# A change to a kernel

A Trainium2 kernel in raw Bass. Each change is traced through the code before it is run; then its result is given, and at the end why.

## The inputs

From the reference program:

~~~python
kernel_name = 'mk_seq_preln_d1_jaxref_r2_c3e78d'
~~~

The reference program's inputs, by name, type and shape:

~~~text
L0_attn_x: float32 [2, 8192, 512]
L0_attn_Wq: float32 [512, 512]
L0_attn_bq: float32 [512]
L0_attn_Wk: float32 [512, 512]
L0_attn_bk: float32 [512]
L0_attn_Wv: float32 [512, 512]
L0_attn_bv: float32 [512]
L0_attn_Wg1: float32 [512, 16]
L0_attn_bg1: float32 [16]
L0_attn_Wg2: float32 [16, 512]
L0_attn_bg2: float32 [512]
L0_ffn_router_w: float32 [64, 512]
L0_ffn_w_gate: float32 [64, 512, 384]
L0_ffn_w_up: float32 [64, 512, 384]
L0_ffn_w_down: float32 [64, 384, 512]
L0_ffn_ws_gate_up: float32 [512, 768]
L0_ffn_ws_down: float32 [384, 512]
~~~

## The kernel

This version passes the check below. Parts that the changes do not touch are left out, as marked.

~~~python
import math
from contextlib import ExitStack
import concourse.bass as bass
from concourse import mybir
ACT = mybir.ActivationFunctionType
ALU = mybir.AluOpType
AX = mybir.AxisListType
f32, f32r, bf16, i32 = mybir.dt.float32, mybir.dt.float32r, mybir.dt.bfloat16, mybir.dt.int32
P = 128
DIM = 512
KC = DIM // P
H, D = 16, 32
C = 64
HC = C // 2
# ... lines 15 to 17 left out
NTOK = BATCH * LEN
TB = 256
NT = TB // P
NCH = TB // C
NBLK = NTOK // TB
E, TOPK, CAP = 64, 8, 256
F = 384
# ... lines 25 to 29 left out
SCALE = 1.0 / math.sqrt(D)
# ... lines 31 to 33 left out
WPART = KC * F
# ... lines 35 to 44 left out
        self.sem, self.n, self.early = sem, n, early
    def after(self, block, k):
        return self.early + self.n * block + k + 1
class Turn:
    def __init__(self, pair, odd):
        self.pair, self.odd = pair, odd
    def value(self, event, k=None, back=0):
        k = event.n - 1 if k is None else k
        return self.pair * (2 * event.n) + event.after(self.odd - back, k)
    def next(self, n=1):
        return Turn(self.pair, self.odd + n)
    @property
    def buf(self):
        return self.odd % 2
# ... lines 59 to 70 left out
def apart(engine, done):
    engine.sem_inc(done, 1)
def phase_tokens(nc, x_rows, Wq, bq, Wk, bk, Wv, bv, Wg1, bg1, Wg2, bg2, router_w, ws_gate_up,
                 ws_down, out_rows, norm_rows, table_dram):
    ctx = ExitStack()
    with ctx:
        def sb(name, shape, dt=f32):
            return ctx.enter_context(nc.sbuf_tensor(name, shape, dt))
        def sem(name):
            return ctx.enter_context(nc.semaphore(name))
        ident = sb("ident", [P, P])
        causal = sb("causal", [P, C])
        decay_mask = sb("decay_mask", [P, P])
        seg_start = sb("seg_start", [P, TB])
        before = sb("before", [P, P], bf16)
# ... lines 86 to 88 left out
        keep = sb("keep", [P, NBLK + 1])
        wq, wk, wv = ([sb(f"{n}{i}", [P, KC, DIM], f32r) for i in "hl"] for n in ("wq", "wk", "wv"))
        wsgu = [sb(f"wsgu{i}", [P, KC, 2 * F], f32r) for i in "hl"]
        wsd = [sb(f"wsd{i}", [P, FC, DIM], f32r) for i in "hl"]
        wg1 = [sb(f"wg1{i}", [P, KC, GP], f32r) for i in "hl"]
# ... lines 94 to 99 stand in the diff
        b1h = sb("b1h", [GP, 1])
        b2 = sb("b2", [P, KC])
        b2h = sb("b2h", [P, KC])
        nowhere = sb("nowhere", [P, SLOTS // P], i32)
        X = [sb(f"X{i}", [P, NT, DIM]) for i in range(2)]
# ... lines 105 to 109 left out
        XN = sb("XN", [P, NT, DIM])
        XT = [sb(f"XT{i}", [P, KC, TB], f32r) for i in "hl"]
# ... lines 112 to 114 left out
        AL = sb("AL", [P, KC, TB])
        EX = sb("EX", [P, KC, TB])
        QT = [sb(f"QT{i}", [P, KC, TB]) for i in range(2)]
        KT = [sb(f"KT{i}", [P, KC, TB]) for i in range(2)]
        QD = sb("QD", [P, KC, TB])
# ... lines 120 to 134 stand in the diff
        X2 = sb("X2", [P, NT, DIM])
        st2 = sb("st2", [P, NT, 6])
# ... lines 137 to 143 left out
        PB = sb("PB", [P, NT, E])
# ... lines 145 to 147 left out
        RP = sb("RP", [P, NT, E])
# ... lines 149 to 158 left out
        toki = sb("toki", [P, NT], i32)
        TG = sb("TG", [P, TB])
# ... lines 161 to 169 stand in the diff
        consts_done = sem("consts_done")
        gate_clear = sem("gate_clear")
        weights_in = sem("weights_in")
        table_clear = sem("table_clear")
        rw_turned = sem("rw_turned")
        rw_ready = sem("rw_ready")
# ... lines 176 to 188 stand in the diff
        slots_used = event("slots_used")
        var1_ready = event("var1_ready")
# ... lines 191 to 195 left out
        xl_ready = event("xl_ready", 2)
# ... lines 197 to 202 left out
        q_filled = event("q_filled", 2)
        q_ready = event("q_ready", 4)
        k_filled = event("k_filled", 2)
        k_ready = event("k_ready", 4)
# ... lines 207 to 210 left out
        qd_ready = event("qd_ready")
        kd_ready = event("kd_ready")
        v_filled = event("v_filled", 2)
        v_ready = event("v_ready", 2)
        ktok_filled = event("ktok_filled", 2)
        ktok_ready = event("ktok_ready", 2)
# ... lines 217 to 233 stand in the diff
        x2_ready = event("x2_ready", 2)
        var2_ready = event("var2_ready", 2)
# ... lines 236 to 238 left out
        x2h_ready = event("x2h_ready", 2)
        x2l_ready = event("x2l_ready", 2)
# ... lines 241 to 258 left out
        READ = {"DK": (dk_used, 0), "G1": (g1_tanh, 1),
                "Qa": (q_ready, 1), "Qb": (q_ready, 3), "G2a": (th_ready, 1), "G2b": (th_ready, 3),
                "Ka": (k_ready, 1), "Kb": (k_ready, 3), "ATr0": (x2_ready, 0), "ATr1": (x2_ready, 1),
                "V0": (v_ready, 0), "V1": (v_ready, 1), "KTok0": (ktok_ready, 0), "KTok1": (ktok_ready, 1),
# ... lines 263 to 275 stand in the diff
            rows = src.rearrange("(c p) n -> p c n", p=P)
            for i, (high, low) in enumerate(zip(pieces_of(w[0], chunks, width), pieces_of(w[1], chunks, width))):
                st = stages[len(staged)]
                st = (st[:, :, :].rearrange("p a b -> p (a b)")[:, 0:chunks * TB].rearrange("p (c n) -> p c n", c=chunks))
                staged.append((st, high, low, rows[:, :, i * TB:(i + 1) * TB]))
        wg1_f = XR[:, 1, 0:KC * GP].rearrange("p (c n) -> p c n", c=KC)
        rw = XR[0:E, 0, 0:DIM]
# ... lines 283 to 290 stand in the diff
            def load_x(t):
                sp.dma_start(X[t.buf][:, :, :], x_rows[t.pair * 2 + t.odd, :, :, :]).then_inc(x_loaded.sem, 16)
            sp.wait_ge(begun, 1)
            load_x(Turn(0, 0))
            for (dst, _, _, src), come in zip(staged[:-1], piece_in):
                sp.dma_start(dst, src).then_inc(come, 16)
            sp.wait_ge(gate_clear, 1)
            sp.dma_start(wg1_f[:, :, 0:GH], Wg1.rearrange("(c p) n -> p c n", p=P)).then_inc(weights_in, 16)
            sp.dma_start(wg2[0:GH, :], Wg2).then_inc(weights_in, 16)
            sp.dma_start(rw, router_w).then_inc(weights_in, 16)
            for dst, src in ((bq4, bq), (bk4, bk), (b2, bg2)):
                sp.dma_start(dst[:, :], src.rearrange("(c p) -> p c", p=P)).then_inc(weights_in, 16)
# ... lines 303 to 315 stand in the diff
                sp.wait_ge(x2_ready.sem, t.value(x2_ready))
                if last:
# ... lines 318 to 324 stand in the diff
                sp.dma_start(out_rows[t.pair * 2 + t.odd, :, :, :], X2[:, :, :]).then_inc(out_stored.sem, 16)
            with sp.Fori(0, NBLK // 2 - 1) as pair:
                for odd in range(2):
                    turn(Turn(pair, odd), False)
            end = NBLK // 2 - 1
# ... lines 330 to 336 stand in the diff
        def _(pool):
            links = [0]
            def link(ins):
                links[0] += 1
                ins.then_inc(pool_chain, 1)
                pool.wait_ge(pool_chain, links[0])
# ... lines 343 to 352 left out
            link(nc.gpsimd.memset(causal[:, :], 0.0))
            for h in range(2):
# ... lines 355 to 361 stand in the diff
                                             fill=0.0, base=0, pattern=[[0, 2], [1, C]], channel_multiplier=-1))
            link(nc.gpsimd.memset(before[:, :], 1.0))
# ... lines 364 to 383 left out
            def bc(ap, n):
                return ap.unsqueeze(2).to_broadcast([ap.shape[0], ap.shape[1], n])
            def decayed_q(t):
                pool.wait_ge(q_ready.sem, t.value(q_ready))
                pool.wait_ge(inverted.sem, t.value(inverted))
                pool.wait_ge(ot_filled.sem, t.value(ot_filled, back=1))
                apart(pool, pool_apart)
                nc.gpsimd.tensor_tensor(QD[:, :, :], QT[t.buf][:, :, :], EX[:, :, :], ALU.mult).then_inc(qd_half.sem, 1)
                pool.wait_ge(qd_half.sem, t.value(qd_half))
                apart(pool, pool_apart)
                first = QD[:, :, :].rearrange("p c (n s) -> p (c n) s", s=C)[:, :, 0:HC]
                r = AL[:, :, :].rearrange("p c (n s) -> p (c n) s", s=C)[:, :, HC - 1]
                nc.gpsimd.tensor_tensor(first, first, bc(r, HC), ALU.mult).then_inc(qd_ready.sem, 1)
# ... lines 397 to 403 stand in the diff
                pool.wait_ge(kd_half.sem, t.value(kd_half))
                apart(pool, pool_apart)
                first = KD[:, :, :].rearrange("p c (n s) -> p (c n) s", s=C)[:, :, 0:HC]
                m = FS[t.buf][:, :, :, 0].rearrange("p c n -> p (c n)")
                nc.gpsimd.tensor_tensor(first, first, bc(m, HC), ALU.mult).then_inc(kd_ready.sem, 1)
# ... lines 409 to 434 left out
        def _(act):
            def normalise(t):
                act.wait_ge(shift1_ready.sem, t.value(shift1_ready))
                act.wait_ge(xt_filled.sem, t.value(xt_filled, back=1))
                for k in range(NT):
                    ins = nc.scalar.activation(XN[:, k, :], X[t.buf][:, k, :], ACT.Identity, bias=sh1[:, k:k + 1],
                                               scale=rs1[:, k:k + 1])
                ins.then_inc(xn_ready.sem, 1)
            def xt_evac(t):
# ... lines 444 to 450 stand in the diff
                act.wait_ge(s1_ready.sem, t.value(s1_ready, back=1))
                nc.scalar.activation(t1[:, :], bank_of("G1")[0:GP, 0:TB], ACT.Tanh, bias=b1h[:, :], scale=0.5).then_inc(g1_tanh.sem, 1)
                nc.scalar.activation(z1[:, :], bank_of("G1")[0:GP, 0:TB], ACT.Identity, bias=b1[:, :], scale=1.0).then_inc(g1_tanh.sem, 1)
            def gate2(t, k):
                act.wait_ge(g2_filled.sem, t.value(g2_filled, k))
                if k == 0:
                    act.wait_ge(kd_ready.sem, t.value(kd_ready, back=1))
                for m in (2 * k, 2 * k + 1):
                    nc.scalar.activation(AL[:, m, :], bank_of("G2a" if k == 0 else "G2b")[:, (m % 2) * TB:(m % 2 + 1) * TB],
                                         ACT.Tanh, bias=b2h[:, m:m + 1], scale=0.25).then_inc(th_ready.sem, 1)
# ... lines 461 to 478 stand in the diff
                    act.wait_ge(at_filled.sem, t.value(at_filled, back=1))
                nc.scalar.activation(OTs[u // 2][:, 2 * (u % 2):2 * (u % 2) + 2, :],
                                     ot_bank[:, 0:2 * P].rearrange("p (a b) -> p a b", a=2),
                                     ACT.Copy).then_inc(ot_evac.sem, 1)
            def x2t(t):
                act.wait_ge(v_filled.sem, t.next().value(v_filled))
                for k in range(2):
                    act.wait_ge(x2t_filled.sem, t.value(x2t_filled, k))
                    nc.scalar.activation(XT[0][:, 2 * k:2 * k + 2, :], bank_of("X2Ta" if k == 0 else "X2Tb")[:, :]
                                         .rearrange("p (a b) -> p a b", a=2), ACT.Copy).then_inc(x2h_ready.sem, 1)
            def hidden_high(t, m):
# ... lines 490 to 492 left out
                nc.scalar.activation(HT[0][:, m, :], WG[:, :], ACT.Copy).then_inc(hh_ready.sem, 1)
# ... lines 494 to 497 left out
            def router_exp(t):
                act.wait_ge(logits_shifted.sem, t.value(logits_shifted))
                nc.scalar.activation(PB[:, :, :], LG[:, :, :], ACT.Exp).then_inc(router_exped.sem, 1)
            def gu(t, m):
# ... lines 502 to 506 left out
                nc.scalar.activation(TG[:, :], bank_of(f"GU{m}")[:, 0:TB], ACT.Tanh, scale=0.5).then_inc(gu_tanh.sem, 1)
            for i, (piece, high, _, _) in enumerate(staged):
# ... lines 509 to 512 left out
                    act.wait_ge(rw_turned, 1)
                nc.scalar.activation(high, piece, ACT.Copy).then_inc(w_high, 1)
# ... lines 515 to 525 stand in the diff
            xt_evac(t)
            gate1(t)
# ... lines 528 to 573 left out
        def _(pe):
            seen = []
            def take(job, t, jobs):
                at = jobs.index(job)
# ... lines 578 to 644 left out
            def state_updates(t, odd, jobs=JOBS):
                o = t if jobs is PROJECT else t.next()
                pe.wait_ge(ktok_ready.sem, o.value(ktok_ready))
                pe.wait_ge(v_ready.sem, o.value(v_ready))
# ... lines 649 to 654 left out
                rows = slice(C * odd, C * odd + C)
                for c in range(odd, NCH, 2):
                    for h in range(H):
                        g, r = divmod(h, 4)
                        col = (c * KC + g) * D
                        last = nc.tensor.matmul(b[D * r:D * r + D, col:col + D],
# ... lines 661 to 706 stand in the diff
                if u == 0:
                    pe.wait_ge(xl_ready.sem, t.next().value(xl_ready, 1))
                for hp in range(4):
                    last = nc.tensor.transpose(pt_bank[:, hp * P:(hp + 1) * P],
                                               PR[u % 2][:, 2 * hp:2 * hp + 2, :].rearrange("p a b -> p (a b)"), ident[:, :])
                last.then_inc(pt_filled.sem, 1)
# ... lines 713 to 748 stand in the diff
                for g in range(KC):
                    last = nc.tensor.transpose(b[:, g * P:(g + 1) * P], OTs[tile][:, g, :], ident[:, :])
# ... lines 751 to 802 left out
            pe.wait_ge(consts_done, 1)
            pe.wait_ge(weights_in, 16 * WEIGHT_DMAS)
# ... lines 805 to 811 stand in the diff
                xt(first, k)
            gate1(first, PROJECT)
            project(first, 0, wq, q_filled, ("Qa", "Qb"), PROJECT)
            for k in range(2):
                gate2(first, k, PROJECT)
            project(first, 1, wq, q_filled, ("Qa", "Qb"), PROJECT)
# ... lines 818 to 823 left out
            pe.wait_ge(v_ready.sem, first.value(v_ready))
            pe.wait_ge(ktok_ready.sem, first.value(ktok_ready))
            for odd in range(2):
                state_updates(first, odd, PROJECT)
            for k in range(2):
                xt(first.next(), k)
# ... lines 830 to 858 stand in the diff
                    values(t, 0, chunks=(2, 3))
# ... lines 860 to 882 left out
                    down(t, 1, (1, 2))
# ... lines 884 to 890 stand in the diff
                links[0] += 1
                t = links[1]
                dve.wait_ge(dve_chain, links[0] if t is None else t.pair * (2 * LINKS) + (START + t.odd * LINKS + links[0]))
            v = nc.vector
            def bc(ap, n):
                return ap.unsqueeze(2).to_broadcast([ap.shape[0], ap.shape[1], n])
            def mid(ap, n):
                return ap.unsqueeze(1).to_broadcast([ap.shape[0], n, ap.shape[1]])
            def segs(ap):
                return ap.rearrange("p c (s t) -> p (c s) t", t=HC)
            def norm1(t):
                dve.wait_ge(x_loaded.sem, t.value(x_loaded))
                for k in range(NT):
                    ins = v.bn_stats(st1[:, k, :], X[t.buf][:, k, :])
                link(ins)
                apart(dve, dve_apart)
                for k in range(NT):
                    ins = v.bn_aggr(mv1[:, k, :], st1[:, k, :])
# ... lines 909 to 918 left out
            def decays(t):
                dve.wait_ge(al_ready.sem, t.value(al_ready))
                dve.wait_ge(qd_ready.sem, t.value(qd_ready, back=1))
                v.memset(segs(EX[:, :, :])[:, :, 0:1], 0.0)
                link(v.tensor_copy(segs(EX[:, :, :])[:, :, 1:HC], segs(AL[:, :, :])[:, :, 0:HC - 1]))
                for m in range(KC):
                    ins = v.tensor_tensor_scan(EX[:, m, :], EX[:, m, :], seg_start[:, :], 0.0, ALU.mult, ALU.add)
                link(ins)
                link(v.tensor_tensor(AL[:, :, :], EX[:, :, :], AL[:, :, :], ALU.mult))
            def products(t):
                v.tensor_copy(FS[t.buf][:, :, :, :].rearrange("p c n a -> p (c n a)"),
                              segs(AL[:, :, :])[:, :, HC - 1]).then_inc(fs_ready.sem, 1)
                dve.wait_ge(fs_ready.sem, t.value(fs_ready))
            def inverse(t, m):
                ins = v.reciprocal(AL[:, m, :], AL[:, m, :])
                if m == KC - 1:
                    ins.then_inc(inverted.sem, 1)
                else:
                    link(ins)
            def values(t, k):
                dve.wait_ge(v_filled.sem, t.value(v_filled, k))
# ... lines 940 to 946 stand in the diff
                dve.wait_ge(ot_filled.sem, t.value(ot_filled, back=1))
                for c in chunks:
                    mid_f, end_f = FS[t.buf][:, :, c, 0], FS[t.buf][:, :, c, 1]
                    if c == 0:
                        ins = v.scalar_tensor_tensor(R[:, c, :, :], S[:, :, :], keep[:, bass.ds(t.pair * 2 + t.odd, 1)],
                                                     bc(mid_f, D), ALU.mult, ALU.mult)
                    else:
                        ins = v.tensor_tensor(R[:, c, :, :], S[:, :, :], bc(mid_f, D), ALU.mult)
                    ins.then_inc(r_ready.sem, 1)
                    dve.wait_ge(r_ready.sem, t.value(r_ready, c))
                    dk = bank_of("DK")[:, c * P:(c + 1) * P].rearrange("p (g e) -> p g e", g=KC)
                    ins = v.tensor_tensor(U[:, :, :], R[:, c, :, :], dk, ALU.add)
                    if c == NCH - 1:
                        ins.then_inc(dk_used.sem, 1)
                        dve.wait_ge(dk_used.sem, t.value(dk_used))
                    else:
# ... lines 963 to 987 stand in the diff
                if u >= 2:
                    dve.wait_ge(ot_filled.sem, t.value(ot_filled, u - 2))
                else:
                    dve.wait_ge(ot_filled.sem, t.value(ot_filled, back=1))
                v.tensor_tensor(WT[u % 2][:, :, :], pt_bank[:, :].rearrange("p (n k) -> p n k", k=P), AM[u % 2][:, :, :],
                                ALU.add).then_inc(w_ready.sem, 1)
            def residual(t, k):
# ... lines 995 to 997 left out
                v.tensor_tensor(X2[:, k, :], bank_of(f"ATr{k}")[:, :], X[t.buf][:, k, :], ALU.add).then_inc(x2_ready.sem, 1)
# ... lines 999 to 1015 left out
            def route_b(t):
# ... lines 1017 to 1021 left out
                for k in range(NT):
                    ins = v.max(top[:, k, :], PB[:, k, :])
                link(ins)
                apart(dve, dve_apart)
                for k in range(NT):
                    ins = v.match_replace(RP[:, k, :], top[:, k, :], PB[:, k, :], -1.0)
# ... lines 1028 to 1035 left out
            def route_c(t):
# ... lines 1037 to 1047 left out
                for k in range(NT):
                    ins = v.max(key8[:, k, :], T1[:, k, :])
# ... lines 1050 to 1052 left out
                v.tensor_scalar(slot8[:, :, :], key8[:, :, :], -1.0, float(NOWHERE), ALU.mult, ALU.add).then_inc(slots_ready.sem, 1)
                dve.wait_ge(slots_ready.sem, t.value(slots_ready))
                link(v.tensor_scalar(tokf[:, :], tokf[:, :], float(TB), None, ALU.add))
# ... lines 1056 to 1069 stand in the diff
                b = bank_of(f"GU{m}")
                link(v.scalar_tensor_tensor(WG[:, :], TG[:, :], 1.0, b[:, 0:TB], ALU.add, ALU.mult))
                v.scalar_tensor_tensor(WG[:, :], WG[:, :], 0.5, b[:, TB:2 * TB], ALU.mult, ALU.mult).then_inc(gu_ready.sem, 1)
            def hidden_low(t, m):
# ... lines 1074 to 1076 left out
                    dve.wait_ge(dn_filled.sem, t.value(dn_filled, back=1))
                v.tensor_tensor(HT[1][:, m, :], WG[:, :], HT[0][:, m, :].bitcast(f32), ALU.subtract).then_inc(hl_ready.sem, 1)
# ... lines 1079 to 1085 stand in the diff
            dve.wait_ge(consts_made, 1)
            for i, (piece, high, low, _) in enumerate(staged):
# ... lines 1088 to 1090 left out
                v.tensor_tensor(low, piece, high.bitcast(f32), ALU.subtract).then_inc(w_low, 1)
            dve.wait_ge(weights_in, 16 * WEIGHT_DMAS)
            dve.wait_ge(rw_ready, 1)
            v.tensor_tensor(rwT[1][:, :, :], bank[0][:, 0:KC * E].rearrange("p (a b) -> p a b", a=KC),
                            rwT[0][:, :, :].bitcast(f32), ALU.subtract).then_inc(w_low, 1)
# ... lines 1096 to 1111 left out
            with dve.Fori(0, NBLK // 2) as pair:
                for odd in range(2):
                    t = Turn(pair, odd)
                    n = t.next()
# ... lines 1116 to 1133 stand in the diff
                    softmax_b(t, 3)
                    norm2(t, 0)
                    weights(t, 3)
                    inverse(n, 1)
# ... lines 1138 to 1159 left out
def phase_experts(nc, w_gate, w_up, w_down, out_flat, norm_dram, table_dram):
    ctx = ExitStack()
    with ctx:
        def sb(name, shape, dt=f32):
            return ctx.enter_context(nc.sbuf_tensor(name, shape, dt))
        def sem(name):
            return ctx.enter_context(nc.semaphore(name))
# ... lines 1167 to 1183 left out
        bank = [ctx.enter_context(nc.psum_tensor(f"ebank{i}", [P, 512], f32)) for i in range(7)]
        TURN, HID, DOWN = (0, 1), (2, 3, 4), (5, 6)
        primed = []
        def event(name, n=1):
            primed.append(Event(sem(name), n, n))
            return primed[-1]
        ident_made = sem("ident_made")
        table_in = sem("table_in")
        pool_apart = sem("pool_apart2")
# ... lines 1193 to 1203 left out
        xl_ready = event("xl_ready", 2)
# ... lines 1205 to 1215 left out
        def _(sp):
# ... lines 1217 to 1235 left out
        def _(pool):
# ... lines 1237 to 1289 left out
        def _(act):
# ... lines 1291 to 1323 left out
        def _(pe):
# ... lines 1325 to 1333 left out
            with pe.Fori(0, E // 2) as pair:
                for odd in range(2):
# ... lines 1336 to 1338 left out
                    for m in range(FC):
                        pe.wait_ge(hf_ready.sem, t.value(hf_ready, m, back=1))
                        for a in range(2):
                            for c in range(KC):
                                at = a * WPART + c * F + m * P
# ... lines 1344 to 1350 left out
                    for m, k in ((0, 0), (1, 0), (0, 1), (1, 1), (2, 0), (2, 1)):
# ... lines 1352 to 1355 left out
                        at = 2 * WPART + m * DIM
# ... lines 1357 to 1363 left out
        def _(dve):
# ... lines 1365 to 1380 left out
            def xl(t):
                for k in range(ST):
                    dve.wait_ge(xh_ready.sem, t.value(xh_ready, k))
                    part = slice(k * P, (k + 1) * P)
# ... lines 1385 to 1439 left out
~~~

## The check

Each version is built for the chip and then run in the instruction-level simulator with its race detector on. The run must end, and the outputs must be finite and agree with the reference within bounds. A version can fail by a data race, a semaphore race, a deadlock, NaN or inf, wrong values, a read of memory that it has not written, or a refusal by the build. The simulator fills memory that was never written with NaN and refuses most reads of bytes that still belong to an earlier tile.

## Change 1, to the kernel above

~~~diff
--- before.py
+++ after.py
@@ -94,6 +94,7 @@
         wg2 = sb("wg2", [GP, DIM])
         rwT = [sb(f"rwT{i}", [P, KC, E], f32r) for i in "hl"]
         bq4 = sb("bq4", [P, KC])
+        bq4s = sb("bq4s", [P, KC])
         bk4 = sb("bk4", [P, KC])
         bvb = sb("bvb", [P, DIM])
         b1 = sb("b1", [GP, 1])
@@ -120,15 +121,14 @@
         KD = sb("KD", [P, KC, TB])
         FS = [sb(f"FS{i}", [P, KC, NCH, 2]) for i in range(2)]
         V = sb("V", [P, NT, DIM])
-        V2 = sb("V2", [P, NT, DIM])
         KTok = sb("KTok", [P, NT, DIM])
         S = sb("S", [P, KC, D])
         U = sb("U", [P, KC, D])
         R = sb("R", [P, NCH, KC, D])
-        MX = sb("MX", [P, 8])
+        MX = [sb(f"MX{i}", [P, 8]) for i in range(2)]
         PR = [sb(f"PR{i}", [P, 8, C]) for i in range(2)]
-        SU = sb("SU", [P, 8])
-        RU = sb("RU", [P, 8])
+        SU = [sb(f"SU{i}", [P, 8]) for i in range(2)]
+        RU = [sb(f"RU{i}", [P, 8]) for i in range(2)]
         AM = [sb(f"AM{i}", [P, 4, P]) for i in range(2)]
         WT = [sb(f"WT{i}", [P, 4, P]) for i in range(2)]
         OTs = [sb(f"OTs{i}", [P, KC, P]) for i in range(2)]
@@ -161,9 +161,8 @@
         WG = sb("WG", [P, TB])
         HT = [sb(f"HT{i}", [P, FC, TB], f32r) for i in "hl"]
         bank = [ctx.enter_context(nc.psum_tensor(f"bank{i}", [P, 512], f32)) for i in range(GB)]
-        s_bank = ctx.enter_context(nc.psum_tensor("s_bank", [P, 512], f32))
+        sa = ctx.enter_context(nc.psum_tensor("sa", [P, 2, 512], f32))
         pt_bank = ctx.enter_context(nc.psum_tensor("pt_bank", [P, 512], f32))
-        a_bank = ctx.enter_context(nc.psum_tensor("a_bank", [P, 512], f32))
         ot_bank = ctx.enter_context(nc.psum_tensor("ot_bank", [P, 512], f32))
         begun = sem("begun")
         consts_made = sem("consts_made")
@@ -176,13 +175,12 @@
         w_high = sem("w_high")
         w_low = sem("w_low")
         pool_chain = sem("pool_chain")
-        pe_apart, dve_apart, pool_apart, sp_apart = (sem(f"{e}_apart") for e in ("pe", "dve", "pool", "sp"))
+        pe_apart, dve_apart, pool_apart = (sem(f"{e}_apart") for e in ("pe", "dve", "pool"))
         primed = []
         def event(name, n=1):
             primed.append(Event(sem(name), n, n))
             return primed[-1]
         x_loaded = event("x_loaded", 16)
-        v_swapped = event("v_swapped", 32)
         rows_stored = event("rows_stored", 16)
         out_stored = event("out_stored", 16)
         scattered = Event(sem("scattered"), 16 * TOPK * NT, 0)
@@ -217,17 +215,15 @@
         dk_filled = event("dk_filled", 2)
         r_ready = event("r_ready", 4)
         dk_used = event("dk_used")
-        s_rows = event("s_rows", 12)
-        a_rows = event("a_rows", 12)
-        s_filled = event("s_filled", 4)
-        s_masked = event("s_masked", 4)
-        a_filled = event("a_filled", 4)
+        a_first = event("a_first", 4)
+        scored = event("scored", 4)
         a_masked = event("a_masked", 4)
-        shifted = event("shifted", 4)
+        max_ready = event("max_ready", 4)
         exped = event("exped", 4)
         p_ready = event("p_ready", 4)
         pt_filled = event("pt_filled", 4)
         w_ready = event("w_ready", 4)
+        o_first = event("o_first", 4)
         ot_filled = event("ot_filled", 4)
         ot_evac = event("ot_evac", 4)
         at_filled = event("at_filled", 2)
@@ -263,13 +259,14 @@
                 "X2Ta": (x2l_ready, 0), "X2Tb": (x2l_ready, 1), "RL": (lt_ready, 0),
                 "RLT": (logits_shifted, 0), "GU0": (gu_ready, 0),
                 "GU1": (gu_ready, 1), "GU2": (gu_ready, 2), "DN0": (out_ready, 0), "DN1": (out_ready, 1)}
-        XT_BANK = (s_bank, pt_bank)
+        XT_BANK = (sa[:, 0, :], pt_bank[:, :])
+        S_COLS, A_COLS = slice(0, 4 * C), slice(4 * C, 8 * C)
         POS_COLS = slice(2 * P, 2 * P + 3 * E)
         def bank_of(job):
             return bank[BANK_OF[job]]
         def pieces_of(w, chunks, width):
             return [w[:, 0:chunks, i:i + TB] for i in range(0, width, TB)]
-        stages = [QT[0], QT[1], KT[0], KT[1], QD, KD, V, V2, KTok, AL, EX]
+        stages = [QT[0], QT[1], KT[0], KT[1], QD, KD, V, X2, KTok, AL, EX]
         staged = []
         for w, src, chunks, width in ((wq, Wq, KC, DIM), (wk, Wk, KC, DIM), (wv, Wv, KC, DIM),
                                       (wsgu, ws_gate_up, KC, 2 * F), (wsd, ws_down, FC, DIM)):
@@ -283,8 +280,6 @@
         staged.append((wg1_f, wg1[0][:, :, :], wg1[1][:, :, :], None))
         WEIGHT_DMAS = 8
         piece_in = [sem(f"piece_in{i}") for i in range(len(staged) - 1)]
-        def heads(half, r=None):
-            return [(4 * g + q, g, q) for g in (2 * half, 2 * half + 1) for q in range(4) if r in (None, q)]
         block = ctx.enter_context(nc.Block())
         @block.sync
         def _(sp):
@@ -303,13 +298,6 @@
             sp.dma_start(b1[0:GH, :], bg1.rearrange("(p o) -> p o", o=1)).then_inc(weights_in, 16)
             sp.dma_start(bvb[:, :], bv.rearrange("(o n) -> o n", o=1).to_broadcast([P, DIM])).then_inc(weights_in, 16)
             load_x(Turn(0, 1))
-            def swap_v(t):
-                sp.wait_ge(ot_filled.sem, t.value(ot_filled, back=1))
-                apart(sp, sp_apart)
-                sp.wait_ge(v_ready.sem, t.value(v_ready))
-                for a, b in ((0, C), (C, 0)):
-                    sp.dma_start(V2[a:a + C, :, :], V[b:b + C, :, :]).then_inc(v_swapped.sem, 16)
-            swap_v(Turn(0, 0))
             sp.wait_ge(consts_made, 1)
             sp.dma_start(table_dram.rearrange("(p c) o -> p (c o)", p=P), nowhere[:, :]).then_inc(table_clear, 16)
             def turn(t, last):
@@ -318,7 +306,6 @@
                     sp.dma_start(X[t.buf][:, :, :], x_rows[0, :, :, :]).then_inc(x_loaded.sem, 16)
                 else:
                     load_x(Turn(t.pair, t.odd + 2))
-                swap_v(t.next())
                 sp.wait_ge(rows_ready.sem, t.value(rows_ready))
                 sp.dma_start(norm_rows[t.pair * 2 + t.odd, :, :, :], XR[:, :, :]).then_inc(rows_stored.sem, 16)
                 sp.wait_ge(out_ready.sem, t.value(out_ready))
@@ -330,7 +317,6 @@
             for odd in range(2):
                 turn(Turn(end, odd), True)
             sp.wait_ge(x_loaded.sem, 16 * (NBLK + 3))
-            sp.wait_ge(v_swapped.sem, 32 * (NBLK + 2))
             sp.wait_ge(rows_stored.sem, 16 * (NBLK + 1))
             sp.wait_ge(out_stored.sem, 16 * (NBLK + 1))
         @block.gpsimd
@@ -355,7 +341,7 @@
                 link(nc.gpsimd.affine_select(out=causal[h * C:(h + 1) * C, :], in_=causal[h * C:(h + 1) * C, :],
                                              compare_op=ALU.is_ge, fill=NEG, base=0, pattern=[[-1, C]],
                                              channel_multiplier=1))
-            link(nc.gpsimd.memset(decay_mask[:, :], 1.0))
+            link(nc.gpsimd.memset(decay_mask[:, :], math.sqrt(D)))
             for h in range(2):
                 link(nc.gpsimd.affine_select(out=decay_mask[h * C:(h + 1) * C, :],
                                              in_=decay_mask[h * C:(h + 1) * C, :], compare_op=ALU.is_gt,
@@ -397,7 +383,7 @@
             def decayed_k(t):
                 pool.wait_ge(k_ready.sem, t.value(k_ready))
                 pool.wait_ge(inverted.sem, t.value(inverted))
-                pool.wait_ge(a_filled.sem, t.value(a_filled, back=1))
+                pool.wait_ge(scored.sem, t.value(scored, back=1))
                 pool.wait_ge(ktok_filled.sem, t.value(ktok_filled, back=1))
                 apart(pool, pool_apart)
                 nc.gpsimd.tensor_tensor(KD[:, :, :], KT[t.buf][:, :, :], AL[:, :, :], ALU.mult).then_inc(kd_half.sem, 1)
@@ -444,7 +430,7 @@
                 act.wait_ge(gu_filled.sem, t.value(gu_filled, back=2))
                 for k in range(2):
                     act.wait_ge(xt_filled.sem, t.value(xt_filled, k))
-                    nc.scalar.activation(XT[0][:, 2 * k:2 * k + 2, :], XT_BANK[k][:, :].rearrange("p (a b) -> p a b", a=2),
+                    nc.scalar.activation(XT[0][:, 2 * k:2 * k + 2, :], XT_BANK[k].rearrange("p (a b) -> p a b", a=2),
                                          ACT.Copy).then_inc(xh_ready.sem, 1)
             def gate1(t):
                 act.wait_ge(g1_filled.sem, t.value(g1_filled))
@@ -461,18 +447,23 @@
             def alpha(t):
                 act.wait_ge(th_ready.sem, t.value(th_ready))
                 nc.scalar.activation(AL[:, :, :], AL[:, :, :], ACT.Copy, bias=0.55, scale=0.45).then_inc(al_ready.sem, 1)
-            def qk_evac(t, k, filled, ready, dst, bias, names):
+            def qk_evac(t, k, filled, ready, dst, bias, scale, names):
                 act.wait_ge(filled.sem, t.value(filled, k))
                 for m in (2 * k, 2 * k + 1):
                     nc.scalar.activation(dst[t.buf][:, m, :], bank_of(names[k])[:, (m % 2) * TB:(m % 2 + 1) * TB],
-                                         ACT.Identity, bias=bias[:, m:m + 1], scale=1.0).then_inc(ready.sem, 1)
+                                         ACT.Identity, bias=bias[:, m:m + 1], scale=scale).then_inc(ready.sem, 1)
             def ktok_evac(t, k):
                 act.wait_ge(ktok_filled.sem, t.value(ktok_filled, k))
                 act.wait_ge(dk_filled.sem, t.value(dk_filled, back=1))
-                nc.scalar.activation(KTok[:, k, :], bank_of(f"KTok{k}")[:, :], ACT.Copy).then_inc(ktok_ready.sem, 1)
+                nc.scalar.activation(KTok[:, k, :], bank_of(f"KTok{k}")[:, :], ACT.Copy,
+                                     scale=math.sqrt(D)).then_inc(ktok_ready.sem, 1)
             def exp(t, u):
-                act.wait_ge(shifted.sem, t.value(shifted, u))
-                nc.scalar.activation(PR[u % 2][:, :, :], PR[u % 2][:, :, :], ACT.Exp, scale=SCALE).then_inc(exped.sem, 1)
+                b = u % 2
+                act.wait_ge(max_ready.sem, t.value(max_ready, u))
+                for j in range(8):
+                    ins = nc.scalar.activation(PR[b][:, j, :], PR[b][:, j, :], ACT.Exp, bias=MX[b][:, j:j + 1], scale=1.0,
+                                               accum_out=SU[b][:, j:j + 1])
+                ins.then_inc(exped.sem, 1)
             def ot(t, u):
                 act.wait_ge(ot_filled.sem, t.value(ot_filled, u))
                 if u % 2 == 0:
@@ -515,11 +506,12 @@
             nc.scalar.activation(rwT[0][:, :, :], bank[0][:, 0:KC * E].rearrange("p (a b) -> p a b", a=KC), ACT.Copy).then_inc(rw_ready, 1)
             nc.scalar.mul(b1h[:, :], b1[:, :], 0.5).then_inc(rw_ready, 1)
             nc.scalar.mul(b2h[:, :], b2[:, :], 0.5).then_inc(rw_ready, 1)
-            act.wait_ge(rw_ready, 3)
+            nc.scalar.mul(bq4s[:, :], bq4[:, :], SCALE).then_inc(rw_ready, 1)
+            act.wait_ge(rw_ready, 4)
             def q_evac(t, k):
-                qk_evac(t, k, q_filled, q_ready, QT, bq4, ("Qa", "Qb"))
+                qk_evac(t, k, q_filled, q_ready, QT, bq4s, SCALE, ("Qa", "Qb"))
             def k_evac(t, k):
-                qk_evac(t, k, k_filled, k_ready, KT, bk4, ("Ka", "Kb"))
+                qk_evac(t, k, k_filled, k_ready, KT, bk4, 1.0, ("Ka", "Kb"))
             act.wait_ge(w_low, len(staged) + 1)
             t = Turn(0, 0)
             normalise(t)
@@ -661,46 +653,43 @@
                                                 KTok[rows, c // 2, h * D:(h + 1) * D],
                                                 V[rows, c // 2, h * D:(h + 1) * D], start=True, stop=True)
                 last.then_inc(dk_filled.sem, 1)
-            def scores(t, u, groups=range(4)):
+            def scores(t, u):
                 tile, half = divmod(u, 2)
-                if u == 0 and 0 in groups:
-                    pe.wait_ge(qd_ready.sem, t.value(qd_ready))
-                    pe.wait_ge(kd_ready.sem, t.value(kd_ready))
-                if 0 in groups:
-                    pe.wait_ge(s_masked.sem, t.value(s_masked, u - 1))
-                    pe.wait_ge(a_masked.sem, t.value(a_masked, u - 1))
-                    if u == 0:
-                        pe.wait_ge(xl_ready.sem, t.next().value(xl_ready, 0))
                 q, k, qd, kd = QT[t.buf], KT[t.buf], QD, KD
-                for r in groups:
-                    rows = slice(D * r, D * r + D)
-                    if r:
-                        pe.wait_ge(s_rows.sem, t.value(s_rows, 3 * u + r - 1))
-                    apart(pe, pe_apart)
-                    for h, g, _ in heads(half, r):
-                        n = h - 8 * half
-                        for cc in range(2):
-                            at = (2 * tile + cc) * C
-                            last_s = nc.tensor.matmul(s_bank[C * cc:C * cc + C, n * C:n * C + C], q[rows, g, at:at + C],
-                                                      k[rows, g, at:at + C], start=True, stop=True)
-                    if r == 3:
-                        last_s.then_inc(s_filled.sem, 1)
-                    else:
-                        last_s.then_inc(s_rows.sem, 1)
-                    if r:
-                        pe.wait_ge(a_rows.sem, t.value(a_rows, 3 * u + r - 1))
-                        apart(pe, pe_apart)
-                    for h, g, _ in heads(half, r):
-                        n = h - 8 * half
+                def inter(rs):
+                    for gl in range(2):
                         for cc in range(2):
                             at = (2 * tile + cc) * C
                             for kh in range(2):
-                                part = C * (n % 2) + HC * kh
-                                col = (n // 2) * P + C * cc
-                                last_a = nc.tensor.matmul(a_bank[part:part + HC, col + HC * kh:col + C],
-                                                          kd[rows, g, at + HC * kh:at + HC * kh + HC],
-                                                          qd[rows, g, at + HC * kh:at + C], start=True, stop=True)
-                    last_a.then_inc(a_filled.sem if r == 3 else a_rows.sem, 1)
+                                for r in rs:
+                                    rows, g = slice(D * r, D * r + D), 2 * half + gl
+                                    part = C * cc + HC * kh
+                                    col = A_COLS.start + (2 * (r // 2) + gl) * C
+                                    last = nc.tensor.matmul(sa[part:part + HC, r % 2, col + HC * kh:col + C],
+                                                            kd[rows, g, at + HC * kh:at + HC * kh + HC],
+                                                            qd[rows, g, at + HC * kh:at + C], start=True, stop=True)
+                    return last
+                def intra():
+                    for gl in range(2):
+                        for cc in range(2):
+                            at = (2 * tile + cc) * C
+                            for r in range(4):
+                                rows, g = slice(D * r, D * r + D), 2 * half + gl
+                                part = C * (r % 2)
+                                col = S_COLS.start + (2 * gl + cc) * C
+                                nc.tensor.matmul(sa[part:part + C, r // 2, col:col + C], q[rows, g, at:at + C],
+                                                 k[rows, g, at:at + C], start=True, stop=True)
+                if u == 0:
+                    pe.wait_ge(qd_ready.sem, t.value(qd_ready))
+                    pe.wait_ge(kd_ready.sem, t.value(kd_ready))
+                    pe.wait_ge(xl_ready.sem, t.next().value(xl_ready, 0))
+                pe.wait_ge(a_masked.sem, t.value(a_masked, u - 1))
+                apart(pe, pe_apart)
+                inter((0, 1)).then_inc(a_first.sem, 1)
+                intra()
+                pe.wait_ge(a_first.sem, t.value(a_first, u))
+                apart(pe, pe_apart)
+                inter((2, 3)).then_inc(scored.sem, 1)
             def turn_probs(t, u):
                 pe.wait_ge(p_ready.sem, t.value(p_ready, u))
                 pe.wait_ge(w_ready.sem, t.value(w_ready, u - 1) if u else t.value(w_ready, back=1))
@@ -713,36 +702,35 @@
             def outputs(t, u):
                 tile, half = divmod(u, 2)
                 pe.wait_ge(w_ready.sem, t.value(w_ready, u))
-                if u == 0:
-                    pe.wait_ge(v_swapped.sem, t.value(v_swapped))
                 if u % 2 == 0:
                     pe.wait_ge(r_ready.sem, t.value(r_ready, 2 * tile + 1))
                 pe.wait_ge(ot_evac.sem, t.value(ot_evac, u - 1))
                 if u == 0:
                     pe.wait_ge(pos_used.sem, t.value(pos_used, back=1))
                 apart(pe, pe_apart)
-                started = set()
-                for h2 in range(2):
-                    rows = slice(C * h2, C * h2 + C)
-                    for h, g, r in heads(half):
-                        if h % 2 != h2:
-                            continue
-                        for cc in range(2):
-                            v = V if h2 == cc else V2
-                            col = (g - 2 * half) * P + C * cc
-                            nc.tensor.matmul(ot_bank[D * r:D * r + D, col:col + C], v[rows, tile, h * D:(h + 1) * D],
-                                             WT[u % 2][rows, (h - 8 * half) // 2, C * cc:C * cc + C],
-                                             start=r not in started, stop=False, skip_group_check=True)
-                            started.add(r)
-                for r in range(4):
-                    for h, g, _ in heads(half, r):
-                        for cc in range(2):
-                            c = 2 * tile + cc
-                            col = (g - 2 * half) * P + C * cc
-                            last = nc.tensor.matmul(ot_bank[D * r:D * r + D, col:col + C], R[D * r:D * r + D, c, g, :],
-                                                    QD[D * r:D * r + D, g, c * C:(c + 1) * C],
-                                                    start=False, stop=True, skip_group_check=True)
-                last.then_inc(ot_filled.sem, 1)
+                def intra(cc):
+                    rows = slice(C * cc, C * cc + C)
+                    for gl in range(2):
+                        for r in range(4):
+                            h, pair = 4 * (2 * half + gl) + r, 2 * (r // 2) + gl
+                            col = gl * P + C * cc
+                            last = nc.tensor.matmul(ot_bank[D * r:D * r + D, col:col + C], V[rows, tile, h * D:(h + 1) * D],
+                                                    WT[u % 2][rows, pair, C * (r % 2):C * (r % 2) + C],
+                                                    start=(cc == 0 and gl == 0), stop=(cc == 1), skip_group_check=True)
+                    return last
+                intra(0).then_inc(o_first.sem, 1)
+                for cc in range(2):
+                    c = 2 * tile + cc
+                    for gl in range(2):
+                        g = 2 * half + gl
+                        col = gl * P + C * cc
+                        for r in range(4):
+                            nc.tensor.matmul(ot_bank[D * r:D * r + D, col:col + C], R[D * r:D * r + D, c, g, :],
+                                             QD[D * r:D * r + D, g, c * C:(c + 1) * C],
+                                             start=False, stop=(cc == 0), skip_group_check=True)
+                pe.wait_ge(o_first.sem, t.value(o_first, u))
+                apart(pe, pe_apart)
+                intra(1).then_inc(ot_filled.sem, 1)
             def turn_out(t, tile):
                 b = take(f"ATr{tile}", t, JOBS)
                 pe.wait_ge(ot_evac.sem, t.value(ot_evac, 2 * tile + 1))
@@ -805,7 +793,7 @@
             for c in range(KC):
                 last = nc.tensor.transpose(bank[0][:, c * E:(c + 1) * E], rw[:, c * P:(c + 1) * P], ident[0:E, 0:E])
             last.then_inc(rw_turned, 1)
-            pe.wait_ge(rw_ready, 3)
+            pe.wait_ge(rw_ready, 4)
             pe.wait_ge(w_low, len(staged) + 1)
             first = Turn(0, 0)
             for k in range(2):
@@ -830,29 +818,25 @@
             with pe.Fori(0, NBLK // 2) as pair:
                 for odd in range(2):
                     t = Turn(pair, odd)
-                    scores(t, 0, (0, 1))
+                    scores(t, 0)
                     gate1(t)
-                    scores(t, 0, (2, 3))
                     project(t, 0, wq, q_filled, ("Qa", "Qb"))
-                    scores(t, 1, (0, 1))
+                    scores(t, 1)
                     gate2(t, 0)
                     turn_probs(t, 0)
                     project(t, 0, wk, k_filled, ("Ka", "Kb"), parts=(0,))
-                    scores(t, 1, (2, 3))
                     gate2(t, 1)
                     outputs(t, 0)
                     project(t, 0, wk, k_filled, ("Ka", "Kb"), parts=(1,))
-                    scores(t, 2, (0, 1))
+                    scores(t, 2)
                     project(t, 1, wq, q_filled, ("Qa", "Qb"), parts=(0,))
                     turn_probs(t, 1)
-                    scores(t, 2, (2, 3))
                     project(t, 1, wq, q_filled, ("Qa", "Qb"), parts=(1,))
                     outputs(t, 1)
                     project(t, 1, wk, k_filled, ("Ka", "Kb"), parts=(0,))
-                    scores(t, 3, (0, 1))
+                    scores(t, 3)
                     values(t, 0, chunks=(0, 1))
                     turn_probs(t, 2)
-                    scores(t, 3, (2, 3))
                     project(t, 1, wk, k_filled, ("Ka", "Kb"), parts=(1,))
                     turn_out(t, 0)
                     outputs(t, 2)
@@ -884,7 +868,7 @@
                     positions(t)
         @block.vector
         def _(dve):
-            LINKS = 51
+            LINKS = 47
             links = [0, None]
             def link(ins):
                 ins.then_inc(dve_chain, 1)
@@ -940,7 +924,6 @@
                 if k == 0:
                     dve.wait_ge(ot_filled.sem, t.value(ot_filled, back=1))
                     dve.wait_ge(dk_filled.sem, t.value(dk_filled, back=1))
-                    dve.wait_ge(v_swapped.sem, t.value(v_swapped, back=1))
                 v.tensor_tensor(V[:, k, :], bank_of(f"V{k}")[:, :], bvb[:, :], ALU.add).then_inc(v_ready.sem, 1)
             def state(t, chunks):
                 dve.wait_ge(dk_filled.sem, t.value(dk_filled))
@@ -963,25 +946,25 @@
                         link(ins)
                     link(v.tensor_tensor(S[:, :, :], U[:, :, :], bc(end_f, D), ALU.mult))
             def softmax_a(t, u):
-                dve.wait_ge(s_filled.sem, t.value(s_filled, u))
-                pr = PR[u % 2][:, :, :]
+                b = u % 2
+                dve.wait_ge(scored.sem, t.value(scored, u))
                 if u >= 2:
                     dve.wait_ge(pt_filled.sem, t.value(pt_filled, u - 2))
                 else:
                     dve.wait_ge(pt_filled.sem, t.value(pt_filled, back=1))
-                v.tensor_tensor(pr, s_bank[:, :].rearrange("p (n k) -> p n k", k=C), mid(causal[:, :], 8),
-                                ALU.add).then_inc(s_masked.sem, 1)
-                dve.wait_ge(s_masked.sem, t.value(s_masked, u))
-                link(v.tensor_reduce(MX[:, :], pr, AX.X, ALU.max))
-                v.tensor_tensor(pr, pr, bc(MX[:, :], C), ALU.subtract).then_inc(shifted.sem, 1)
-                dve.wait_ge(a_filled.sem, t.value(a_filled, u))
-                v.tensor_tensor(AM[u % 2][:, :, :], a_bank[:, :].rearrange("p (n k) -> p n k", k=P),
-                                mid(decay_mask[:, :], 4), ALU.mult).then_inc(a_masked.sem, 1)
+                mask = causal[:, :].unsqueeze(1).unsqueeze(1).to_broadcast([P, 2, 4, C])
+                link(v.tensor_tensor(PR[b][:, :, :].rearrange("p (x n) k -> p x n k", x=2),
+                                     sa[:, :, S_COLS].rearrange("p x (n k) -> p x n k", k=C), mask, ALU.add))
+                v.tensor_reduce(MX[b][:, :], PR[b][:, :, :], AX.X, ALU.max, negate=True).then_inc(max_ready.sem, 1)
+                later = decay_mask[:, 0:C].unsqueeze(1).unsqueeze(1).to_broadcast([P, 2, 4, C])
+                v.tensor_tensor(AM[b][:, :, :].rearrange("p n (x k) -> p x n k", x=2),
+                                sa[:, :, A_COLS].rearrange("p x (n k) -> p x n k", k=C), later,
+                                ALU.mult).then_inc(a_masked.sem, 1)
             def softmax_b(t, u):
+                b = u % 2
                 dve.wait_ge(exped.sem, t.value(exped, u))
-                link(v.tensor_reduce(SU[:, :], PR[u % 2][:, :, :], AX.X, ALU.add))
-                link(v.reciprocal(RU[:, :], SU[:, :]))
-                v.tensor_tensor(PR[u % 2][:, :, :], PR[u % 2][:, :, :], bc(RU[:, :], C), ALU.mult).then_inc(p_ready.sem, 1)
+                link(v.reciprocal(RU[b][:, :], SU[b][:, :]))
+                v.tensor_tensor(PR[b][:, :, :], PR[b][:, :, :], bc(RU[b][:, :], C), ALU.mult).then_inc(p_ready.sem, 1)
             def weights(t, u):
                 dve.wait_ge(pt_filled.sem, t.value(pt_filled, u))
                 dve.wait_ge(a_masked.sem, t.value(a_masked, u))
@@ -1056,14 +1039,14 @@
             def low_part(filled, ready, t, k, source):
                 dve.wait_ge(filled.sem, t.value(filled, k))
                 half = slice(2 * k, 2 * k + 2)
-                v.tensor_tensor(XT[1][:, half, :], source[:, :].rearrange("p (a b) -> p a b", a=2),
+                v.tensor_tensor(XT[1][:, half, :], source.rearrange("p (a b) -> p a b", a=2),
                                 XT[0][:, half, :].bitcast(f32), ALU.subtract).then_inc(ready.sem, 1)
             def xt_low(t):
                 for k in range(2):
                     low_part(xh_ready, xl_ready, t, k, XT_BANK[k])
             def x2t_low(t):
                 for k in range(2):
-                    low_part(x2h_ready, x2l_ready, t, k, bank_of("X2Ta" if k == 0 else "X2Tb"))
+                    low_part(x2h_ready, x2l_ready, t, k, bank_of("X2Ta" if k == 0 else "X2Tb")[:, :])
             def hidden(t, m):
                 dve.wait_ge(gu_tanh.sem, t.value(gu_tanh, m))
                 dve.wait_ge(hl_ready.sem, t.value(hl_ready, m - 1) if m else t.value(hl_ready, back=1))
@@ -1079,7 +1062,7 @@
             def total(t, k):
                 dve.wait_ge(dn_filled.sem, t.value(dn_filled, k))
                 v.tensor_tensor(X2[:, k, :], bank_of(f"DN{k}")[:, :], X2[:, k, :], ALU.add).then_inc(out_ready.sem, 1)
-            v.memset(a_bank[:, :], 0.0)
+            v.memset(sa[:, :, :], 0.0)
             v.memset(carry[:, :], 0.0)
             v.memset(S[:, :, :], 0.0).then_inc(consts_done, 1)
             dve.wait_ge(consts_done, 1)
@@ -1116,18 +1099,19 @@
                     links[0], links[1] = 0, t
                     softmax_a(t, 0)
                     silu1(n)
+                    state(t, (0, 1))
                     softmax_b(t, 0)
-                    state(t, (0, 1))
+                    state(t, (2,))
                     weights(t, 0)
                     softmax_a(t, 1)
-                    state(t, (2, 3))
+                    state(t, (3,))
+                    decays(n)
                     softmax_b(t, 1)
-                    decays(n)
                     products(n)
                     weights(t, 1)
                     softmax_a(t, 2)
+                    inverse(n, 0)
                     softmax_b(t, 2)
-                    inverse(n, 0)
                     weights(t, 2)
                     softmax_a(t, 3)
                     residual(t, 0)
~~~

### Trace

**Step 1, the hunks.**
- Allocations: `bq4s` is added and `V2` dropped. `MX`, `SU` and `RU` become pairs.
- PSUM: `s_bank` and `a_bank` become `sa [P, 2, 512]`.
- Events: `v_swapped`, `s_rows`, `a_rows`, `s_filled`, `s_masked`, `a_filled`, `shifted` and `sp_apart` go. `a_first`, `scored`, `max_ready` and `o_first` come, n=4 each.
- `XT_BANK` holds APs, `S_COLS`/`A_COLS` are 0:256 and 256:512, and `X2` replaces `V2` as a stage. `heads` goes.
- SP: `swap_v` and its final wait go.
- Pool: `decay_mask` holds sqrt(D), and `decayed_k` waits on `scored`.
- ACT: q is scaled by SCALE, KTok by sqrt(D), and `exp` runs as eight activations with bias and `accum_out`. `rw_ready` reaches 4.
- PE: `scores` and `outputs` are rewritten and the loop calls merged.
- DVE: `LINKS` is 47, softmax changes, the memset covers `sa`, and the loop is reordered.

**Step 2, allocation and staging.** SBUF loses `V2` (4096 bytes a partition) and gains under 2.1 KB even with generous padding. PSUM replaces two one-bank tensors by one of two banks, so the total is unchanged. The pieces number 2+2+2+3+2 = 11 and the stages are 11. `X2` is [128, 2, 512], giving 1024 elements for chunks*TB = 1024. The first other write of `X2` is `residual`, in the DVE queue behind every `low` that read the stage, and each `low` follows its `high`.

**Step 3, link count.** Old `softmax_a` linked once (the max) and old `softmax_b` twice. New `softmax_a` links once (the mask add) and new `softmax_b` once (the reciprocal). Four units save 4, and 51 - 4 = 47. Splitting `state` into (0,1), (2,), (3,) keeps its links, because they depend on c alone. The constant agrees.

**Step 4, layout.** `intra` puts head 4g+r at partitions C*(r%2), bank r//2, slot 2*gl+cc. The PR slot is 4*(r//2)+2*gl+cc. `turn_probs` transposes slots 2hp and 2hp+1, so hp = 2*(r//2)+gl, rows are C*cc+k and columns C*(r%2)+q. `outputs` reads `WT[rows C*cc, 2*(r//2)+gl, C*(r%2)...]`, which matches. `inter` writes partitions C*cc+HC*kh, bank r%2, column block 2*(r//2)+gl. The AM view sends bank x and block n to `AM[p, n, x*C+k]`, the same place. For head 13, r=1 and g=3: half 1, gl=1, pair 1, columns 64..127 on both paths. V rows C*cc hold the keys of chunk cc, so the swapped copy is no longer needed.

**Step 5, scaling.** S becomes (q·k)·SCALE, and exp uses scale 1 with the negated max. The bias is scaled through `bq4s`. QD carries SCALE, the A mask restores sqrt(D), and KTok's sqrt(D) enters DK, U, S and R, cancelling against QD. Masked entries are more negative than before, and each row keeps its diagonal.

**Step 6, unwritten A corners.** For kh=1, columns 0..31 of a block are never written by `inter`. `v.memset(sa[:, :, :], 0.0)` precedes `consts_done`, which PE awaits before any transpose. XT later overwrites bank 0 in full, A columns included. Do those leftovers matter? They are finite normalised values, and the mask is 0 where q < k, so the product is 0.

**Step 7, row tiles in one bank.** Can two row tiles write one bank and quadrant together? In `inter((0,1))` r=0 uses bank 0 and r=1 bank 1. In `intra`, r=0 and 1 share bank 0 on partitions 0..63 and 64..127, and r=2 and 3 do the same in bank 1; the quadrants differ. `inter((2,3))` reuses the banks of r=0,1 in the same 32x32 shape, and is held by `pe.wait_ge(a_first.sem, t.value(a_first, u))`.
The remaining boundary is `inter` to `intra`: row tile 0 wrote bank 0 at partition 96, and then row tile 1 writes partitions 64..127 with no wait. The shapes differ (32x32, then 32x64). The Trainium skill's PSUM page records the collision for different row tiles of one tiling mode. It does not record one across modes. The old `outputs` also wrote quadrant 1 from rows 64..127 and then from rows 32..63 unwaited, across a mode change. This supports the order without proving it for the new shape pair.

**Step 8, `outputs`.** `intra(0)` starts each quadrant r at gl=0, clearing that quadrant's bits. gl=1 overwrites clear columns. The state products add on cc=0 and overwrite on cc=1, and `intra(1)` adds on cc=1. State products for quadrant r come only from row tile r. The two K=64 row tiles are separated by the `o_first` wait. Sums are complete.

**Step 9, completion and reuse.** `intra` in `scores` has no increment. `scored` rides the last matmul, and the TensorE page says matmuls complete in program order. DVE reads S (linked), then A with `a_masked`, and PE awaits `a_masked(u-1)`. At u=0 the value equals the previous turn's fourth increment, or the priming. XT data in bank 0 is held by `xl_ready`. The opposite direction, `xt` overwriting `sa`, sits in a left-out body. `p_ready(3)` and `w_ready(3)` both come later in DVE order than the A read.

**Step 10, removed waits.** `v_swapped` implied `v_ready` for `outputs`. `state_updates` waits `v_ready` for that same turn earlier on PE, in the prologue for turn 0. DVE overwrites V after `ot_filled` and `dk_filled`, back=1; V2's readers no longer exist.

**Step 11, small buffers.** ACT reads `MX[b]` after `max_ready(u)`, and DVE rewrites it at u+2, after awaiting `exped(u)`. `SU[b]` is rewritten by exp u+2, gated by `max_ready(u+2)`, behind the linked reciprocal of u. `bq4s` is awaited through `rw_ready` 4. `bq4` landed before `rw_turned`.

**Step 12, operand legality.** Each new `tensor_tensor` has one PSUM input and at most three free dimensions (512, 64, 1). The AM output has steps 64, 128, 1. Outputs are fp32 in SBUF. The bias is [P,1]. Whether `negate=True` is accepted is not stated; its use is ordinary in form.

**Step 13, deadlock.** DVE at `decays(n)` needs `al_ready`, hence PE `gate2(t, 1)`. Before it PE needs `a_masked(0)`, `p_ready(0)` and, if a bank holds DK, `dk_used` from `state(t, (3,))`. All precede `decays` on DVE. `softmax_a(1)` needs `scores(t, 1)`, now issued earlier. `softmax_a(2)` needs `outputs(t, 0)`, which needs `w_ready(0)` and `r_ready(1)`, both already given. ACT needs `max_ready(1)` for exp 1, given before `decays` in either ACT order. Last trip: the events advance 4 per turn unchanged, and SP no longer awaits swaps. No cycle appears.

**Step 14, weighing.** No certain fault was found. The riskiest access is `intra` writing `sa` behind `inter((0, 1))` from another row tile. The same-mode reuse is closed by the `a_first` wait, and the cross-mode boundary rests on the matmul shapes. A PSUM conflict there is the main residual risk, with the unseen `xt` guard next. The forecast is that the version passes.

Verdict before the run: it passes the check (chance of passing: 80 in 100).

### Result

The version passed the check. It also gave the right result on a Trainium2 chip.

## Why change 1 passed

A near version failed with a data race:

~~~text
PsumBankConflict: PSUM bank conflict (core 0): PE WRITE(ot_bank) and the earlier PE WRITE(ot_bank) both use PSUM bank 7, partitions 0-31, and nothing orders them: the earlier instruction is PE instruction #385 and engine PE is only synchronized with PE instructions through #366. PSUM collision: two Tensor Engine matmuls from different row tiles (stationary operands at SBUF partitions 0 and 64, tiling mode 64x32) write the same PSUM bank quadrant (partitions 0-31 and 0-31) without ordering. The PE array runs different row tiles of one tiling mode concurrently; on trn2 this is NRT error 1004 (PSUM_COLLISION) at 4 or more fp32 columns per matmul and silently wrong sums at 1-2 columns.
[cut]
~~~

From that version to this one:

~~~diff
--- before.py
+++ after.py
@@ -224,4 +224,5 @@
         pt_filled = event("pt_filled", 4)
         w_ready = event("w_ready", 4)
+        o_first = event("o_first", 4)
         ot_filled = event("ot_filled", 4)
         ot_evac = event("ot_evac", 4)
@@ -280,6 +281,4 @@
         WEIGHT_DMAS = 8
         piece_in = [sem(f"piece_in{i}") for i in range(len(staged) - 1)]
-        def heads(half, r=None):
-            return [(4 * g + q, g, q) for g in (2 * half, 2 * half + 1) for q in range(4) if r in (None, q)]
         block = ctx.enter_context(nc.Block())
         @block.sync
@@ -720,5 +719,5 @@
                                                     start=(cc == 0 and gl == 0), stop=(cc == 1), skip_group_check=True)
                     return last
-                intra(0)
+                intra(0).then_inc(o_first.sem, 1)
                 for cc in range(2):
                     c = 2 * tile + cc
@@ -730,4 +729,6 @@
                                              QD[D * r:D * r + D, g, c * C:(c + 1) * C],
                                              start=False, stop=(cc == 0), skip_group_check=True)
+                pe.wait_ge(o_first.sem, t.value(o_first, u))
+                apart(pe, pe_apart)
                 intra(1).then_inc(ot_filled.sem, 1)
             def turn_out(t, tile):
~~~

The place most easily broken is `ot_bank` in `outputs`. `intra(cc)` takes `V` and `WT` from `rows = slice(C * cc, C * cc + C)`, so cc=0 uses the row tile at partition 0 and cc=1 the one at 64. For each r both write `ot_bank[D * r:D * r + D, ...]`, the same quadrant; different columns do not separate them.

The deciding rule is in the message and on the PSUM page of the Trainium skill: different row tiles of one tiling mode run concurrently and must not write one bank and quadrant unordered.

The near version had a bare `intra(0)` and no wait before `intra(1)`. Its message names partitions 0 and 64, mode 64x32, `ot_bank`, quadrant 0-31, which fits r=0. The 32-row state products between the two calls gave no ordering. Here `intra(0).then_inc(o_first.sem, 1)` sits on the last matmul of the group, and `pe.wait_ge(o_first.sem, t.value(o_first, u))` holds `intra(1)` until it completes.

The kernel before the change needed no such wait: `if h % 2 != h2: continue` gave rows 0-63 only even r and rows 64-127 only odd r, so their quadrants differed. `scores` has the like guard in `a_first` between `inter((0, 1))` and `inter((2, 3))`. The near version on a chip: not run.

The trace in hindsight. The forecast was right. Step 8 decided it: "The two K=64 row tiles are separated by the `o_first` wait" is the line whose absence failed the near version. Step 7 is incomplete where it calls `inter` to `intra` "the remaining boundary": `intra` to `inter((2, 3))` is a second mode change between different row tiles in the same bank and quadrants (row tile 1, then row tile 2, in bank 0 on partitions 64 to 127), and the `a_first` wait covers only `inter((0, 1))`, not `intra`. The checker accepted that one too. The recounts hold: 11 pieces for 11 stages, `LINKS` 51 - 4 = 47, eight weight DMAs, and head 13 in pair 1, columns 64 to 127. Step 14 ranked the unwaited `inter` to `intra` mode change in `scores` as riskiest; the checker accepted it and the chip result was right, as with `negate=True` in step 12. Part of step 9 (the `xt` guard) and of step 13 (bank holding DK, ACT order) rested on left-out lines.

To carry over. When matmuls into one PSUM bank are regrouped, list for each 32-partition quadrant the stationary operand's row tile and tiling mode. Where two row tiles of one mode meet there, look for a wait on the first group's completion, since matmuls of another mode in between gave no ordering in the near version.
